# A change to a kernel

A Trainium2 kernel in Tile for eight cores. Each change is traced through the code before it is run; then its result is given, and at the end why.

## The inputs

From the reference program:

~~~python
kernel_name = 'mk_conv_preact_d4_conv_nhwc32_b369cd'
~~~

The reference program's inputs, by name, type and shape, before any split over the cores:

~~~text
x: bfloat16 [16, 224, 224, 32]
L0_conv_gamma: bfloat16 [32]
L0_conv_beta: bfloat16 [32]
L0_conv_moving_mean: bfloat16 [32]
L0_conv_moving_var: bfloat16 [32]
L1_conv_R_real: bfloat16 [32, 32, 32, 32]
L1_conv_R_imag: bfloat16 [32, 32, 32, 32]
L1_conv_W: bfloat16 [32, 32]
L1_conv_b: bfloat16 [32]
L2_conv_W: bfloat16 [7, 7, 1, 32]
L2_conv_b: bfloat16 [32]
L3_conv_R_real: bfloat16 [32, 32, 64, 64]
L3_conv_R_imag: bfloat16 [32, 32, 64, 64]
~~~

## The kernel

This version passes the check below. Parts that the changes do not touch are left out, as marked.

~~~python
import math
import ml_dtypes
import numpy as np
import concourse.bass as bass
from concourse import mybir
from concourse.libnrt import (
    PhysicalAddress,
    get_dma_mask_from_physical,
    logical_to_physical_core_id,
)
from concourse.kernels.custom_comms.mesh import tile_mesh_alltoall_device
BF = mybir.dt.bfloat16
F32 = mybir.dt.float32
I32 = mybir.dt.int32
AL = mybir.AluOpType
AF = mybir.ActivationFunctionType
AX = mybir.AxisListType
GROUPS = [list(range(8))]
N = 224
J = 112
# ... lines 21 to 30 left out
def _row(t, r):
# ... lines 32 to 39 left out
    return h if 0 <= h < N else None
# ... lines 41 to 46 left out
def _zero_sum(m):
    b = m.astype(ml_dtypes.bfloat16).astype(np.float64)
    ulp = 2.0 ** (np.floor(np.log2(np.maximum(np.abs(b), 1e-30))) - 7)
    for k in range(1, m.shape[1]):
        used = set()
        for _ in range(40):
            e = b[:, k].sum()
# ... lines 54 to 63 left out
ALPHA2 = N / 256.0
def _consts():
    c = {}
    h = np.arange(N)
    s = 1.0 / 16.0
    for name, K in (("1", 32), ("3", 64)):
        a = np.arange(K)
        ang = 2 * np.pi * ((np.outer(h, a)) % N) / N
        Fm = np.stack([np.cos(ang) * s, -np.sin(ang) * s], -1).reshape(N, 2 * K)
# ... lines 73 to 79 left out
        D = np.cos(np.pi * (h[None] + 0.5) * k / N) * np.where(k == 0, 1.0, math.sqrt(2.0)) / 16.0
        D = _zero_sum(D.T).T
        Dj = np.zeros((128, 2, K))
        for q in range(2):
            Dj[:J, q] = D[:, q::2].T
        c["D" + name] = Dj.reshape(128, -1)
        Dm = np.zeros((128, 2, J))
# ... lines 87 to 90 left out
        Gm = np.stack([np.cos(ang) * w * s, -np.sin(ang) * w * s], -1).reshape(N, 2 * K)
# ... lines 92 to 98 left out
        else:
            G = np.zeros((128, 2, 128))
            for u in range(2):
                for t2 in range(2):
                    G[:, u, 64 * t2:64 * t2 + 56] = Gm[112 * u + 56 * t2:112 * u + 56 * t2 + 56].T
# ... lines 104 to 106 left out
    for t in range(4):
        for p in range(128):
            hi = _in_row(t // 2, p)
            if hi is None:
                continue
            for r in range(64):
                ho = _row(t, r)
                if ho is None:
                    continue
                sel[p, t, r] = hi == ho
                for k, sc in enumerate(SCALES):
                    lo = (sc - 1) // 2
                    B[p, t, k, r] = -lo <= hi - ho <= sc - 1 - lo
# ... lines 120 to 122 left out
    for k, d in enumerate((-1.5, -0.5, 0.5, 1.5)):
# ... lines 124 to 126 left out
    S3 = np.zeros((128, 2, 64))
    S3[:64, 0] = np.eye(64)
    S3[64:, 1] = np.eye(64)
    c["S3"] = S3.reshape(128, -1)
    own = np.zeros((128, 1))
    own[0:56] = 1
    own[64:120] = 1
    c["own"] = own
    A = np.zeros((128, 56, 128))
    for ho in range(56):
        for par in range(2):
            for r in range(62):
                hi = r if r < 59 else r - 62
                dh = hi - ho + 3
                if 0 <= dh < 7:
                    A[par * 7 + dh, ho, par * 64 + r] = 1
    bf = np.concatenate([c[k] for k in ("F1", "F3", "D1", "D3", "M1", "M3", "G1", "G3", "B", "S", "IK", "I", "S3", "own")], 1)
    offs, o = {}, 0
    for k in ("F1", "F3", "D1", "D3", "M1", "M3", "G1", "G3", "B", "S", "IK", "I", "S3", "own"):
# ... lines 146 to 152 left out
    f["M32"] = ((p[:, None] % 32) // 2 == ch[None] // 2) / (2.0 * N * N)
# ... lines 154 to 162 left out
    f["own"] = own
# ... lines 164 to 170 left out
def kernel(tc, ins, outs):
    nc = tc.nc
    PS = bass.MemoryType.PSUM
    out = outs[0]
    pid = nc.sync.partition_id()
    pida = nc.scalar.partition_id()
    bfc, bo, f32c, fo, a_np = _consts()
    cb_d = nc.inline_tensor(bfc, name="cbf")
    cf_d = nc.inline_tensor(f32c, name="cf32")
    a_d = nc.inline_tensor(a_np, name="cband")
    V, S, T, P = nc.vector, nc.scalar, nc.tensor, nc.gpsimd
    ENG = [0]
    def mm(o, l, r, start=True, stop=True, pos=None):
        kw = {} if pos is None else {"tile_position": pos}
        T.matmul(o, l, r, start=start, stop=stop, **kw)
    def evac(o, i, eng=None):
        ENG[0] += 1
        if eng == "v" or (eng is None and ENG[0] % 2):
# ... lines 189 to 201 stand in the diff
        def cfv(k):
            o, n = fo[k]
            return cf[:, o:o + n]
        Ib = cbv("I")
        If = cfv("I")
        one = cfv("one")
        Bm = cbv("B").rearrange("p (t k r) -> p t k r", t=4, k=4)
        Sm = cbv("S").rearrange("p (t r) -> p t r", t=4)
        eps = cfv("eps")
        def rsqrt(dst, v, n, name):
            t_ = st.tile([128, n], F32, name="rs" + name)
            yi = dst[:].bitcast(I32)
            V.tensor_scalar(yi, v[:].bitcast(I32), 1, None, AL.logical_shift_right)
            V.tensor_scalar(yi, yi, -1, 0x5F375A00, AL.mult, AL.add)
            for _ in range(3):
                V.tensor_tensor(t_[:], dst[:], dst[:], AL.mult)
                V.tensor_tensor(t_[:], t_[:], v[:], AL.mult)
                V.tensor_scalar(t_[:], t_[:], -0.5, 1.5, AL.mult, AL.add)
                V.tensor_tensor(dst[:], dst[:], t_[:], AL.mult)
        X = [None, None]
        Xv = [None, None]
        XL = 32 * 4 * J
        def alloc_X(s, pool, **kw):
            X[s] = pool.tile([128, XL + 16], BF, name=f"X{s}", **kw)
            Xv[s] = X[s][:, :XL].rearrange("p (c t j) -> p c t j", c=32, t=4)
            V.memset(X[s][:, XL:], 0.0)
# ... lines 228 to 234 stand in the diff
        V.tensor_scalar(gv[:], par[:, 3, :], 1e-3, None, AL.add)
        rsqrt(Gc, gv, 32, "G")
        V.tensor_tensor(Gc[:], Gc[:], par[:, 0, :], AL.mult)
# ... lines 238 to 251 stand in the diff
            cfv("m4").unsqueeze(1).broadcast_to([128, 32, 4]),
# ... lines 253 to 265 stand in the diff
            var = st.tile([128, n], F32, name="var" + name)
            V.tensor_tensor(var[:], mean, mean, AL.mult)
            V.tensor_tensor(var[:], ex2, var[:], AL.subtract)
            V.tensor_scalar(var[:], var[:], 0.0, 1e-5, AL.max, AL.add)
# ... lines 270 to 302 stand in the diff
            mean = tots[:, 0:32]
            var, r = rstd(mean, tots[:, 32:64], 32, "0")
            ext = pool.tile([128, 64], F32, name="ext")
            V.memset(ext[:], 0.0)
            xq = xin[0:112].rearrange("p u (q w) c -> p (u q) (w c)", q=4)
            tr = [pool.tile([128, 1792], BF, name="tr%d" % k) for k in range(2)]
            OPS = (AL.max, AL.min)
            for i in range(1, 8):
                for k, op in enumerate(OPS):
                    V.tensor_tensor(tr[k][0:112], xq[:, 0] if i == 1 else tr[k][0:112], xq[:, i], op)
            w = 28
            while w >= 7:
                for k, op in enumerate(OPS):
                    a = tr[k]
                    V.tensor_tensor(a[0:112, 0:32 * w], a[0:112, 0:32 * w], a[0:112, 32 * w:64 * w], op)
                w //= 2
            for k, op in enumerate(OPS):
# ... lines 320 to 333 stand in the diff
                V.tensor_tensor(nx[:, 32 * k:32 * k + 32], eb[:, 32 * k:32 * k + 32], mean, AL.subtract)
                V.tensor_tensor(nx[:, 32 * k:32 * k + 32], nx[:, 32 * k:32 * k + 32], r[:], AL.mult)
            mx = pool.tile([128, 1], F32, name="mx")
            mn = pool.tile([128, 1], F32, name="mn")
            V.tensor_reduce(mx[:], nx[:, 0:32], AX.X, AL.max)
            V.tensor_reduce(mn[:], nx[:, 32:64], AX.X, AL.min)
            di = pool.tile([128, 1], F32, name="di")
            V.tensor_tensor(di[:], mx[:], mn[:], AL.subtract)
            V.tensor_scalar(di[:], di[:], 1e-7, None, AL.add)
            V.reciprocal(di[:], di[:])
            mn2 = pool.tile([128, 1], F32, name="mn2")
            V.tensor_scalar(mn2[:], mn[:], 1.0 + 2e-6, None, AL.mult)
            Ac = pool.tile([128, 32], F32, name="Ac")
            V.tensor_scalar(Ac[:], r[:], di[:], None, AL.mult)
            tau = pool.tile([128, 32], F32, name="tau")
            V.reciprocal(tau[:], r[:])
            V.tensor_scalar(tau[:], tau[:], mn2[:], None, AL.mult)
            V.tensor_tensor(tau[:], tau[:], mean, AL.add)
            return tau, Ac
        def L0_main(s, xin, tau, Ac, pool):
            for cg in range(8):
                for ci in range(4):
                    c = 4 * cg + ci
                    V.tensor_scalar(
                        zr[0:123, ci, :, 8:232], xin[0:123, :, :, c], tau[0:123, c:c + 1], Ac[0:123, c:c + 1], AL.subtract, AL.mult
                    )
                z = zr[0:123].rearrange("p c u w -> p (c u) w")
                ss = [pool.tile([128, 8, 240], BF, name="s%dt" % k, bufs=2) for k in (2, 4, 8)]
                s2, s4, s8 = [x[0:123] for x in ss]
                V.tensor_tensor(s2[:, :, 0:239], z[:, :, 0:239], z[:, :, 1:240], AL.add)
                V.tensor_tensor(s4[:, :, 1:238], s2[:, :, 0:237], s2[:, :, 2:239], AL.add)
                V.tensor_tensor(s8[:, :, 3:236], s4[:, :, 1:234], s4[:, :, 5:238], AL.add)
                sv = [x.rearrange("p (c u) w -> p c u w", u=2) for x in (s2, s4, s8, s8)]
                Ls = []
                for kp in range(2):
                    L = pool.tile([128, 2, 4, 4, J], BF, name="L", bufs=3)
                    for q in range(2):
                        for u in range(2):
                            m = pb.tile([128, 2, 512], F32, name="m", tag="big")
                            for t2 in range(2):
                                for k2 in range(2):
                                    k = 2 * kp + k2
                                    shifts = (-4, 4) if k == 3 else (0,)
                                    for si, sh in enumerate(shifts):
                                        o = 8 + sh + q
                                        mm(
                                            m[64 * k2:64 * k2 + 64, t2, 0:448],
                                            Bm[0:123, 2 * u + t2, k, :],
# ... lines 382 to 384 left out
                                            pos=(0, 64 * k2),
# ... lines 386 to 392 left out
                    Ls.append(L)
                for ch in range(2):
                    nm = pb.tile([128, 2, 512], F32, name="nm", tag="big")
                    for b in range(2):
                        ci = 2 * ch + b
                        c = 4 * cg + ci
                        for kp in range(2):
                            for q in range(2):
                                mm(
# ... lines 402 to 406 left out
                                    pos=(0, 64 * q),
                                )
                        for t in range(4):
                            for q in range(2):
                                mm(
                                    nm[64 * q:64 * q + 64, b, t * J:(t + 1) * J],
                                    Sm[0:123, t, :],
                                    xin[0:123, t // 2, q:q + 223:2, c],
                                    start=False,
                                    stop=t == 3,
                                    pos=(0, 64 * q),
                                )
                        dst = X[s][:, 448 * c:448 * c + 448]
                        if b == 0:
                            V.tensor_scalar(dst, nm[:, b, 0:448], Bc[:, c:c + 1], None, AL.add)
                        else:
                            S.activation(dst, nm[:, b, 0:448], AF.Identity, bias=Bc[:, c:c + 1])
        onesb = cp.tile([128, 1], BF, name="onesb")
        V.memset(onesb[:], 1.0)
# ... lines 426 to 433 stand in the diff
                sv = st.tile([128, 32], F32, name="sv")
                onf = cfv("own")
                dve = [g for g in range(16) if g % 3 != 2 or name == "1"]
                for g in range(16):
                    sq = mp.tile([128, 896], BF, name="sq", tag="sq", bufs=2)
                    xs_ = X[s][:, 896 * g:896 * g + 896]
                    for b in range(7):
                        mm(ps[:, g:g + 1], X[s][:, 896 * g + 128 * b:896 * g + 128 * b + 128], own, start=b == 0, stop=b == 6)
                    if g not in dve:
                        S.activation(sq[:], xs_, AF.Square, accum_out=acc[:, g:g + 1])
                        continue
                    V.tensor_tensor(sq[:], xs_, xs_, AL.mult)
                    for b in range(7):
                        mm(ps2[:, g:g + 1], sq[:, 128 * b:128 * b + 128], own, start=b == 0, stop=b == 6)
                V.tensor_scalar(sv[:, 0:16], ps[:, 0:16], 1.0 / (2.0 * N * N), None, AL.mult)
                if len(dve) == 16:
                    V.tensor_scalar(sv[:, 16:32], ps2[:, 0:16], 1.0 / (2.0 * N * N), None, AL.mult)
                else:
                    V.tensor_scalar(sv[:, 16:32], acc[:], onf[:, 0:1], 1.0 / (2.0 * N * N), AL.mult, AL.mult)
# ... lines 453 to 459 stand in the diff
                _, r = rstd(tots[:, 0:16], tots[:, 16:32], 16, "g" + name)
                return tots[:, 0:16], r
            def perpart(v, name, mk="M16"):
                j = st.tile([128, 16], F32, name="pj")
                o = st.tile([128, 1], F32, name=name)
                V.scalar_tensor_tensor(j[:], v, 1.0, cfv(mk), AL.mult, AL.mult, accum_out=o[:])
                return o
            def fwd(s, L, K, gl):
                mean, r = gstats(s, L)
                rp = perpart(r[:], "rp" + L)
                rpc = perpart(r[:], "rpc" + L, "M16c")
                mpp = perpart(mean, "mp" + L)
                rm = st.tile([128, 1], F32, name="rm" + L)
                V.tensor_tensor(rm[:], rp[:], mpp[:], AL.mult)
                V.tensor_scalar(rp[:], rp[:], ALPHA2 ** -2, None, AL.mult)
                Fm = cbv("F" + L).rearrange("p (t a) -> p t a", t=4)
                Dv = cbv("D" + L).rearrange("p (q k) -> p q k", q=2)
                Tt = mp.tile([128, 2, 2 * K, 32], BF, name="Tt", tag="T")
                nch = 512 // (2 * K)
                for cc in range(32 // nch):
                    tp = pb.tile([128, 2, 512], F32, name="tp", tag="big")
                    for ci in range(nch):
                        c = cc * nch + ci
                        for t in range(4):
                            for q in range(2):
                                base = (c * 4 + t) * J
                                mm(
                                    tp[:, q, ci * 2 * K:(ci + 1) * 2 * K],
                                    X[s][64 * q:64 * q + 56, base:base + 128],
# ... lines 489 to 491 left out
                                    pos=(64 * q, 0),
                                )
                    for q in range(2):
                        evac(
                            Tt[0:J, q, :, cc * nch:(cc + 1) * nch].rearrange("p a c -> p c a"),
                            tp[0:J, q, :].rearrange("p (c a) -> p c a", c=nch),
                        )
                Vs = (mp if L == "1" else W[0]).tile([128, 8, gl * K], BF, name="Vs" + L, tag="Vs" + L, bufs=2)
# ... lines 500 to 502 left out
                for gg in range(G // gpt):
                    vp = pb.tile([128, 2, 512], F32, name="vp", tag="big")
                    vf = vp[:].rearrange("p b f -> p (b f)")
                    for gi in range(gpt):
                        g = gg * gpt + gi
                        for q in range(2):
                            mm(
                                vf[:, gi * K:gi * K + K],
                                Tt[0:J, q, 4 * g:4 * g + 4, :].rearrange("p a c -> p (a c)"),
                                Dv[0:J, q, :],
# ... lines 513 to 515 left out
                    V.tensor_scalar(Vf[:, gg * gpt * K:(gg + 1) * gpt * K], vf[:, 0:gpt * K], rp[:], None, AL.mult)
                    if gg == 0:
                        rms = st.tile([128, 1], F32, name="rms" + L)
                        V.tensor_scalar(rms[:], rm[:], N / ALPHA2, None, AL.mult)
                        V.tensor_scalar(Vf[0:32, 0:1], vf[0:32, 0:1], rp[0:32], rms[0:32], AL.mult, AL.subtract)
                Vr = (mp if L == "1" else W[0]).tile([128, 8, gl * K], BF, name="Vr" + L, tag="Vr" + L, bufs=2)
                tile_mesh_alltoall_device(tc, Vr[:], Vs[:], replica_groups=GROUPS)
                return rpc, rm, Vr
            def mix(s, L, K, gl, Rq, Vr):
                npair = gl * K
                Yr = (mp if L == "1" else W[0]).tile([128, 8, npair], BF, name="Yr" + L, tag="Vs" + L, bufs=2)
                ppt = min(npair, 128)
                for h in range(npair // ppt):
                    yp = pb.tile([128, 2, 512], F32, name="yp", tag="big")
                    yf = yp[:].rearrange("p b f -> p (b f)")
                    for pi in range(ppt):
                        pr = h * ppt + pi
                        for k2 in range(2):
                            sl = slice(64 * k2, 64 * k2 + 64)
                            mm(yf[sl, 8 * pi:8 * pi + 8], Rq[sl, pr, :], Vr[sl, :, pr], pos=(64 * k2, 64 * k2))
                    evac(
# ... lines 537 to 539 left out
                Y = (mp if L == "1" else W[0]).tile([128, 8, npair], BF, name="Y" + L, tag="Vr" + L, bufs=2)
                tile_mesh_alltoall_device(tc, Y[:], Yr[:], replica_groups=GROUPS)
                return Y
            def inv_u(s, L, K, Y):
                G = K // 2
                Yg = Y[:].rearrange("p d (g k) -> p (d g) k", k=K)
                Yt = mp.tile([128, 32, 2 * K], BF, name="Yt", tag="R1")
                gpt = 8
                for gg in range(G // gpt):
                    yp = pb.tile([128, 8, 128], BF, name="ytp", tag="big")
                    for gi in range(gpt):
                        T.transpose(yp[0:K, gi, :], Yg[:, gg * gpt + gi, :], Ib)
                    evac(
                        Yt[0:K, :, gg * gpt * 4:(gg + 1) * gpt * 4].rearrange("p i a -> p a i"),
                        yp[0:K].rearrange("p g (a i) -> p (g a) i", i=32),
                    )
                U = mp.tile([128, 32, 224], BF, name="U", tag="T")
                Mv = cbv("M" + L)
                for i4 in range(8):
                    up = pb.tile([128, 2, 512], F32, name="up", tag="big")
                    for ii in range(4):
                        i = 4 * i4 + ii
                        mm(up[0:2 * K, ii // 2, (ii % 2) * 224:(ii % 2) * 224 + 224], Yt[0:K, i, :], Mv[0:K, :], pos=(0, 0))
                    evac(
                        U[0:2 * K, 4 * i4:4 * i4 + 4, :].rearrange("p (b i) w -> p b (i w)", b=2),
                        up[0:2 * K, :, 0:448],
                    )
                return U
            def build_R(L, K, gl):
                npair = gl * K
                Rq = (mp if L == "1" else W[0]).tile([128, npair, 64], BF, name="Rq" + L, tag="R" + L)
                re, im = ins[f"L{L}_conv_R_real"], ins[f"L{L}_conv_R_imag"]
                for g in range(gl):
                    for v, order in enumerate(((re, im), (im, re))):
                        rn = W[0].tile([128, 32, K], BF, name="rn", tag="xT", bufs=2)
# ... lines 575 to 580 left out
                        dst = Rq[:, g * K:(g + 1) * K, 32 * v:32 * v + 32]
                        src = rn[:].rearrange("p i b -> p b i")
                        if v == 0:
                            S.activation(dst, src, AF.Copy, scale=cfv("sgn")[:, 0:1])
                        else:
                            V.tensor_copy(dst, src)
                return Rq
            def build_band():
                ws = cp.tile([14, 4, 2, 32], BF, name="ws")
                V.memset(ws[:], 0.0)
                at = mp.tile([14, 56, 128], BF, name="at", tag="T")
                nc.sync.dma_start(at[:].rearrange("p a b -> p (a b)"), a_d[:])
                for par_ in range(2):
                    for q in range(2):
                        for s4 in range(4):
                            dw = 2 * (s4 - 2 + q) + par_ - q + 3
                            if 0 <= dw < 7:
                                nc.sync.dma_start(ws[7 * par_:7 * par_ + 7, s4, q, :], ins["L2_conv_W"][:, dw, 0, :])
                band = mp.tile([128, 256, 64], BF, name="band", tag="xinB")
                P.memset(band[:, :, 56:64], 0.0)
                for h4 in range(14):
                    bp = pb.tile([128, 4, 256], F32, name="bp", tag="big")
                    for hh in range(4):
                        mm(bp[:, hh, :], at[:, 4 * h4 + hh, :], ws[:].rearrange("p s q c -> p (s q c)"))
                    evac(band[:, :, 4 * h4:4 * h4 + 4].rearrange("p m h -> p h m"), bp[:])
                return band
            def inv1(s, rp, rm, U):
                G1 = cbv("G1").rearrange("p (t r) -> p t r", t=4)
                BDs = st.tile([128, 128], BF, name="BDs")
                V.tensor_scalar(BDs[:], BD[:], rp[:], None, AL.mult)
                for jb in range(7):
                    tp = pb.tile([128, 16, 128], BF, name="xtp", tag="big")
                    for ji in range(16):
                        j = 16 * jb + ji
                        T.transpose(tp[:, ji, :], X[s][:, j:j + 127 * J + 1:J], Ib)
                    xT = W[0].tile([128, 16, 128], BF, name="xT", tag="xT", bufs=2)
                    evac(xT[:], tp[:], "s")
                    for j8 in range(2):
                        j0 = 16 * jb + 8 * j8
                        vp = pb.tile([128, 2, 512], F32, name="v1", tag="big")
                        vv = vp[:].rearrange("p b (c t j) -> p b c t j", c=32, t=4)
                        for b in range(2):
                            for ji in range(4):
                                mm(vv[:, b, :, :, ji], xT[:, 8 * j8 + 4 * b + ji, :], BDs[:], start=ji == 0, stop=False)
                        for b in range(2):
                            for t in range(4):
                                for q in range(2):
                                    j1 = q * J + j0 + 4 * b
                                    mm(
                                        vv[64 * q:64 * q + 64, b, :, t, :],
                                        G1[0:64, t, :],
                                        U[0:64, :, j1:j1 + 4],
                                        start=False,
                                        stop=t == 3,
                                        pos=(0, 64 * q),
                                    )
                        for b in range(2):
                            j1 = j0 + 4 * b
                            xv = X[s][:, :XL].rearrange("p (x j) -> p x j", j=J)[:, :, j1:j1 + 4]
                            V.scalar_tensor_tensor(
                                xv, vp[:, b].rearrange("p (x j) -> p x j", j=4), 0.0, xv, AL.max, AL.add
                            )
# ... lines 643 to 649 stand in the diff
                V.tensor_scalar(bt[:], bt[:], N / ALPHA2, None, AL.mult)
                V.tensor_scalar(Y[0:32, 0, 0:1], Y[0:32, 0, 0:1], bt[:], None, AL.add)
            def L2(s, band):
                mean, r = gstats(s, "2")
                sc = st.tile([128, 16], F32, name="sc2")
                V.tensor_scalar(sc[:], r[:], 2.25, None, AL.mult)
                for cg in range(4):
                    xm = W[0].tile([128, 8, 4, 116], BF, name="xm", tag="mid", bufs=2)
                    P.memset(xm[:, :, :, 0:2], 0.0)
                    P.memset(xm[:, :, :, 114:116], 0.0)
                    for c2 in range(4):
                        g = 4 * cg + c2
                        cs = slice(2 * c2, 2 * c2 + 2)
                        src = Xv[s][:, 2 * g:2 * g + 2]
                        mg = mean[:, g:g + 1]
                        V.tensor_scalar(xm[:, cs, 1:3, 2:114], src[:, :, 1:3], mg, None, AL.subtract)
                        for e, t in enumerate((0, 3)):
                            V.tensor_scalar(
                                xm[:, cs, t, 2:114], src[:, :, t], mg, cfv("edge")[:, e:e + 1], AL.subtract, AL.mult
                            )
                    for c4 in range(2):
                        y = W[0].tile([128, 4, 4 * J], BF, name="y2", tag="xT", bufs=2)
                        for cp2 in range(2):
                            cv = pb.tile([128, 2, 512], F32, name="cv", tag="big")
                            for b in range(2):
                                c8 = 4 * c4 + 2 * cp2 + b
                                c = 8 * cg + c8
                                for s4 in range(4):
                                    for q in range(2):
                                        pofs = s4 - 2 + q
                                        mm(
                                            cv[64 * q:64 * q + 64, b, 0:448],
                                            band[:, (s4 * 2 + q) * 32 + c, :],
                                            xm[:, c8, :, 2 + pofs:2 + pofs + J],
                                            start=s4 == 0,
                                            stop=s4 == 3,
                                            pos=(0, 64 * q),
                                        )
                                S.activation(
                                    y[:, 2 * cp2 + b, :],
                                    cv[:, b, 0:448],
                                    AF.Relu,
                                    bias=b2s[:, c:c + 1],
                                    scale=sc[:, c // 2:c // 2 + 1],
                                )
# ... lines 695 to 785 stand in the diff
                zr = pa.tile([128, 4, 2, 240], BF, name="zr")
# ... lines 787 to 793 stand in the diff
                ta = L0_stats(1, xs[1], pa)
                alloc_X(1, mp, tag="xinA")
                f1[0] = fwd(0, "1", 32, 2)
                Y1[0] = mix(0, "1", 32, 2, Rq1, f1[0][2])
                L0_main(1, xs[1], ta[0], ta[1], pa)
            with tc.tile_pool(name="phB", bufs=1, reuse_waits="tile") as pB:
                W[0] = pB
                f1[1] = fwd(1, "1", 32, 2)
                band = build_band()
                Rq3 = build_R("3", 64, 4)
                Y1[1] = mix(1, "1", 32, 2, Rq1, f1[1][2])
                def stage1(s):
                    rpc, rm, _ = f1[s]
                    betafix(Y1[s], rm)
                    inv1(s, rpc, rm, inv_u(s, "1", 32, Y1[s]))
                stage1(0)
                L2(0, band)
                f3[0] = fwd(0, "3", 64, 4)
# ... lines 812 to 818 stand in the diff
~~~

## The check

Each version is built for the chip and then run in the instruction-level simulator with its race detector on. The run must end, and the outputs must be finite and agree with the reference within bounds. A version can fail by a data race, a semaphore race, a deadlock, NaN or inf, wrong values, a read of memory that it has not written, or a refusal by the build. The simulator fills memory that was never written with NaN and refuses most reads of bytes that still belong to an earlier tile. Tile gives a tile its slot at its first write; tiles of one tag take their slots in the order in which the code first writes them, while other ready work may be reordered; a deadlock over slots is found when the kernel is built.

## Change 1, to the kernel above

~~~diff
--- before.py
+++ after.py
@@ -189,13 +189,11 @@
             V.tensor_copy(o, i)
         else:
             S.copy(o, i)
-    with tc.tile_pool(name="const", bufs=1) as cp, tc.tile_pool(name="big", bufs=3, space=PS) as pb, tc.tile_pool(
-        name="sm", bufs=2, space=PS
-    ) as psm, tc.tile_pool(name="stat", bufs=2) as st, tc.tile_pool(name="dram", bufs=1, space=bass.MemoryType.DRAM) as dp:
+    with tc.tile_pool(name="const", bufs=1) as cp, tc.tile_pool(name="big", bufs=4, space=PS) as pb, tc.tile_pool(name="stat", bufs=2) as st, tc.tile_pool(name="dram", bufs=1, space=bass.MemoryType.DRAM) as dp:
         cb = cp.tile([128, bfc.shape[1]], BF, name="cb")
         cf = cp.tile([128, f32c.shape[1]], F32, name="cf")
-        nc.sync.dma_start(cb[:], cb_d[:])
-        nc.sync.dma_start(cf[:], cf_d[:])
+        nc.scalar.dma_start(cb[:], cb_d[:])
+        nc.scalar.dma_start(cf[:], cf_d[:])
         def cbv(k):
             o, n = bo[k]
             return cb[:, o:o + n]
@@ -228,7 +226,7 @@
         alloc_X(0, cp)
         par = cp.tile([128, 4, 32], BF, name="par")
         for i, k in enumerate(("gamma", "beta", "moving_mean", "moving_var")):
-            nc.sync.dma_start(par[:, i, :], ins["L0_conv_" + k][:].unsqueeze(0).broadcast_to([128, 32]))
+            nc.gpsimd.dma_start(par[:, i, :], ins["L0_conv_" + k][:].unsqueeze(0).broadcast_to([128, 32]))
         Gc = cp.tile([128, 32], F32, name="Gc")
         Bc = cp.tile([128, 32], F32, name="Bc")
         gv = cp.tile([128, 32], F32, name="gv")
@@ -238,14 +236,14 @@
         V.tensor_tensor(Bc[:], Gc[:], par[:, 2, :], AL.mult)
         V.tensor_tensor(Bc[:], par[:, 1, :], Bc[:], AL.subtract)
         bL1 = cp.tile([32, 1], BF, name="bL1")
-        nc.sync.dma_start(bL1[:], ins["L1_conv_b"][:].unsqueeze(1))
+        nc.gpsimd.dma_start(bL1[:], ins["L1_conv_b"][:].unsqueeze(1))
         b2 = cp.tile([128, 32], BF, name="b2")
-        nc.sync.dma_start(b2[:], ins["L2_conv_b"][:].unsqueeze(0).broadcast_to([128, 32]))
+        nc.gpsimd.dma_start(b2[:], ins["L2_conv_b"][:].unsqueeze(0).broadcast_to([128, 32]))
         b2s = cp.tile([128, 32], F32, name="b2s")
         V.tensor_scalar(b2s[:], b2[:], 2.25, None, AL.mult)
         wb = cp.tile([128, 128], BF, name="wb")
         w4 = cp.tile([128, 32], BF, name="w4")
-        nc.sync.dma_start(w4[:], ins["L1_conv_W"][:, :].unsqueeze(1).broadcast_to([32, 4, 32]))
+        nc.gpsimd.dma_start(w4[:], ins["L1_conv_W"][:, :].unsqueeze(1).broadcast_to([32, 4, 32]))
         V.tensor_tensor(
             wb[:].rearrange("p (c t) -> p c t", t=4),
             w4[:].unsqueeze(2).broadcast_to([128, 32, 4]),
@@ -253,13 +251,13 @@
             AL.mult,
         )
         w1 = cp.tile([32, 32], BF, name="w1")
-        nc.sync.dma_start(w1[:], ins["L1_conv_W"][:, :])
+        nc.gpsimd.dma_start(w1[:], ins["L1_conv_W"][:, :])
         WT = cp.tile([32, 32], BF, name="WT")
-        pw1 = psm.tile([32, 32], BF, name="pw1", tag="sm")
+        pw1 = pb.tile([32, 32], BF, name="pw1", tag="big")
         T.transpose(pw1[:], w1[:], Ib[0:32, 0:32])
         V.tensor_copy(WT[:], pw1[:])
         BD = cp.tile([128, 128], BF, name="BD")
-        pw = psm.tile([128, 128], BF, name="pw", tag="sm")
+        pw = pb.tile([128, 128], BF, name="pw", tag="big")
         T.transpose(pw[:], wb[:], Ib)
         V.tensor_copy(BD[:], pw[:])
         def rstd(mean, ex2, n, name):
@@ -270,33 +268,33 @@
             r = st.tile([128, n], F32, name="r" + name)
             rsqrt(r, var, n, name)
             return var, r
-        def L0_load(s, tag):
+        def L0_load(s, tag, eng):
             xin = mp.tile([128, 2, N, 32], BF, name=f"xin{s}", tag=tag)
             for u in range(2):
                 for qt in range(4):
                     wsl = slice(56 * qt, 56 * qt + 56)
-                    nc.sync.dma_start(xin[0:112, u, wsl, :], ins["x"][s, 112 * u:112 * u + 112, wsl, :])
+                    eng.dma_start(xin[0:112, u, wsl, :], ins["x"][s, 112 * u:112 * u + 112, wsl, :])
                 lo = (112, 101)[u]
-                nc.sync.dma_start(xin[112:123, u], ins["x"][s, lo:lo + 11])
+                eng.dma_start(xin[112:123, u], ins["x"][s, lo:lo + 11])
             return xin
         def L0_stats(s, xin, pool):
-            gp = psm.tile([128, 128], F32, name="gp", tag="sm")
-            sp = psm.tile([128, 1], F32, name="sp", tag="sm")
+            gs = pb.tile([128, 2, 512], F32, name="gp", tag="big")
+            gp, sp = gs[:, 0, 0:128], gs[:, 1, 0:1]
             n = 0
             for u in range(2):
                 for b in range(56):
                     blk = xin[0:112, u, 4 * b:4 * b + 4, :].rearrange("p w c -> p (w c)")
-                    mm(gp[:], blk, blk, start=n == 0, stop=n == 111)
-                    mm(sp[:], blk, cbv("own")[0:1, :].broadcast_to([112, 1]) if False else onesb[0:112, :], start=n == 0, stop=n == 111)
+                    mm(gp, blk, blk, start=n == 0, stop=n == 111)
+                    mm(sp, blk, cbv("own")[0:1, :].broadcast_to([112, 1]) if False else onesb[0:112, :], start=n == 0, stop=n == 111)
                     n += 1
             s2 = pool.tile([128, 2], F32, name="s2")
             junk = pool.tile([128, 128], F32, name="junk")
-            V.scalar_tensor_tensor(junk[:], gp[:], 1.0, If, AL.mult, AL.mult, accum_out=s2[:, 1:2])
-            V.tensor_copy(s2[:, 0:1], sp[:])
+            V.scalar_tensor_tensor(junk[:], gp, 1.0, If, AL.mult, AL.mult, accum_out=s2[:, 1:2])
+            V.tensor_copy(s2[:, 0:1], sp)
             tmp = pool.tile([128, 64], F32, name="tmps")
             for k in range(2):
                 V.tensor_scalar(tmp[:, 32 * k:32 * k + 32], cfv("M32"), s2[:, k:k + 1], None, AL.mult)
-            tot = psm.tile([128, 64], F32, name="tot", tag="sm")
+            tot = pb.tile([128, 64], F32, name="tot", tag="big")
             mm(tot[:], one, tmp[:])
             tots = pool.tile([128, 64], F32, name="tots")
             V.tensor_copy(tots[:], tot[:])
@@ -320,14 +318,14 @@
                 V.tensor_reduce(
                     ext[0:112, 32 * k:32 * k + 32], tr[k][0:112, 0:224].rearrange("p (w c) -> p c w", c=32), AX.X, op
                 )
-            et = psm.tile([64, 128], F32, name="et", tag="sm")
+            et = pb.tile([64, 128], F32, name="et", tag="big")
             T.transpose(et[:, 0:112], ext[0:112, :], If[0:112, 0:112])
             ev = pool.tile([64, 1], F32, name="ev")
             V.tensor_reduce(ev[0:32], et[0:32, 0:112], AX.X, AL.max)
             V.tensor_reduce(ev[32:64], et[32:64, 0:112], AX.X, AL.min)
             dg = pool.tile([64, 64], F32, name="dg")
             V.tensor_scalar(dg[:], If[0:64, 0:64], ev[:], None, AL.mult)
-            eb = psm.tile([128, 64], F32, name="eb", tag="sm")
+            eb = pb.tile([128, 64], F32, name="eb", tag="big")
             mm(eb[:], one[0:64, :], dg[:])
             nx = pool.tile([128, 64], F32, name="nx")
             for k in range(2):
@@ -426,8 +424,8 @@
         with tc.tile_pool(name="main", bufs=1, reuse_waits="tile") as mp:
             W = [None]
             def gstats(s, name):
-                ps = psm.tile([128, 32], F32, name="gst", tag="sm")
-                ps2 = psm.tile([128, 32], F32, name="gst2", tag="sm")
+                psb = pb.tile([128, 2, 512], F32, name="gst", tag="big")
+                ps, ps2 = psb[:, 0, 0:32], psb[:, 1, 0:32]
                 own = cbv("own")
                 acc = st.tile([128, 16], F32, name="acc")
                 V.memset(acc[:], 0.0)
@@ -453,7 +451,7 @@
                     for a in range(0, 15, 3):
                         V.tensor_scalar(sv[:, 16 + a:18 + a], ps2[:, a:a + 2], 1.0 / (2.0 * N * N), None, AL.mult)
                     V.tensor_scalar(sv[:, 31:32], ps2[:, 15:16], 1.0 / (2.0 * N * N), None, AL.mult)
-                tot = psm.tile([128, 32], F32, name="gtot", tag="sm")
+                tot = pb.tile([128, 32], F32, name="gtot", tag="big")
                 mm(tot[:], one, sv[:])
                 tots = st.tile([128, 32], F32, name="gtots")
                 V.tensor_copy(tots[:], tot[:])
@@ -643,7 +641,7 @@
             def betafix(Y, rm):
                 rmb = st.tile([128, 1], BF, name="rmb")
                 V.tensor_copy(rmb[:], rm[:])
-                pbt = psm.tile([32, 1], F32, name="pbt", tag="sm")
+                pbt = pb.tile([32, 1], F32, name="pbt", tag="big")
                 mm(pbt[:], WT[:], rmb[0:32, :], pos=(0, 0))
                 bt = st.tile([32, 1], F32, name="bt")
                 V.tensor_tensor(bt[:], bL1[:], pbt[:], AL.subtract)
@@ -695,91 +693,135 @@
                         x0 = 3584 * cg + 1792 * c4
                         xv = X[s][:, x0:x0 + 1792]
                         V.tensor_tensor(xv, xv, y[:].rearrange("p c f -> p (c f)"), AL.add)
-            stage = [dp.tile([7, N, N * 32], BF, name=f"stage{s}") for s in range(2)]
-            def L3_out(s, U):
+            stage = dp.tile([8, 7, 112, 1792], BF, name="stage")
+            def out_piece(s, U, pc, O):
+                u, w0 = pc // 4, 56 * (pc % 4)
                 G3 = cbv("G3").rearrange("p (u r) -> p u r", u=2)
                 S3 = cbv("S3").rearrange("p (q r) -> p q r", q=2)
-                with tc.collective(replica_groups=GROUPS, shared_outs=[stage[s][:]], sems=4, stream=f"o{s}") as cc:
-                    for pc in range(4):
-                        u, wh = pc // 2, pc % 2
-                        O = W[0].tile([128, 112, 32], BF, name="O", tag="mid", bufs=2)
-                        for jb in range(0, 7, 2):
-                            nb = min(2, 7 - jb)
-                            op = pb.tile([128, 2, 512], F32, name="op", tag="big")
-                            ov = op[:].rearrange("p b (j q c) -> p b j q c", j=8, q=2)
-                            for b in range(nb):
-                                j0 = 56 * wh + 8 * (jb + b)
-                                for q in range(2):
-                                    mm(
-                                        ov[:, b, :, q, :],
-                                        G3[:, u, :],
-                                        U[:, :, q * J + j0:q * J + j0 + 8].rearrange("p c j -> p j c"),
-                                        start=q == 0,
-                                        stop=False,
-                                    )
-                            for b in range(nb):
-                                j0 = 56 * wh + 8 * (jb + b)
-                                for q in range(2):
-                                    for t2 in range(2):
-                                        mm(
-                                            ov[64 * t2:64 * t2 + 64, b, :, q, :],
-                                            S3[:, q, :],
-                                            Xv[s][:, :, 2 * u + t2, j0:j0 + 8].rearrange("p c j -> p j c"),
-                                            start=False,
-                                            stop=q == 1,
-                                            pos=(0, 64 * t2),
-                                        )
-                            evac(
-                                O[:, 16 * jb:16 * (jb + nb), :].rearrange("p w c -> p (w c)"),
-                                op[:].rearrange("p b f -> p (b f)")[:, 0:512 * nb],
+                for bs in ((0, 1), (2, 3)):
+                    bs = [b for b in bs if 8 * b < 28]
+                    op = pb.tile([128, 2, 512], F32, name="op", tag="big")
+                    blk = []
+                    for bi, b in enumerate(bs):
+                        nj = min(8, 28 - 8 * b)
+                        ov = op[:, bi, 0:64 * nj].rearrange("p (j q c) -> p j q c", j=nj, q=2)
+                        blk.append((ov, w0 // 2 + 8 * b, nj))
+                    for ov, j0, nj in blk:
+                        for q in range(2):
+                            mm(
+                                ov[:, :, q, :],
+                                G3[:, u, :],
+                                U[:, :, q * J + j0:q * J + j0 + nj].rearrange("p c j -> p j c"),
+                                start=q == 0,
+                                stop=False,
                             )
+                    for ov, j0, nj in blk:
+                        for q in range(2):
+                            for t2 in range(2):
+                                mm(
+                                    ov[64 * t2:64 * t2 + 64, :, q, :],
+                                    S3[:, q, :],
+                                    Xv[s][:, :, 2 * u + t2, j0:j0 + nj].rearrange("p c j -> p j c"),
+                                    start=False,
+                                    stop=q == 1,
+                                    pos=(0, 64 * t2),
+                                )
+                    n = sum(64 * x[2] for x in blk)
+                    evac(
+                        O[:, 16 * bs[0]:16 * bs[0] + n // 32, :].rearrange("p w c -> p (w c)"),
+                        op[:].rearrange("p b f -> p (b f)")[:, 0:n],
+                    )
+            def store_own(s, pc, O):
+                u, w0 = pc // 4, 56 * (pc % 4)
+                for t2 in range(2):
+                    r0 = 112 * u + 56 * t2
+                    nc.scalar.dma_start(
+                        out[s, r0:r0 + 56, w0:w0 + 56, :].rearrange("h w c -> h (w c)"),
+                        O[64 * t2:64 * t2 + 56].rearrange("p w c -> p (w c)"),
+                        cond=pida == 0,
+                    )
+            def send(cc, sem, dsts, srcs, first, sync):
+                for di, src in enumerate(srcs):
+                    for arm in tc.SwitchCoreId([mybir.EngineType.Pool], n=128):
+                        lg = arm.logical
+                        me = lg % 8
+                        if me == 0:
+                            if first and di == 0:
+                                cc.wait_entry_barrier(synchronizes=sync)
+                            continue
+                        dst = logical_to_physical_core_id(lg - me, arm.node_id_4, trn_type="TRN2")
+                        pa_ = PhysicalAddress.from_phys(dst)
+                        mask = get_dma_mask_from_physical(int(arm) % 128, dst)
+                        NENG[me] = bin(mask).count("1")
+                        cc.remote_dma(
+                            dsts(me - 1, di),
+                            src,
+                            remote_sem=sem,
+                            pid=pa_.pnc,
+                            routing_id=pa_.rid,
+                            dma_engine_mask=mask,
+                        )
+            def arrive(cc, sem, acq):
+                for arm in tc.SwitchCoreId([mybir.EngineType.Pool], n=128):
+                    if arm.logical % 8 == 0:
+                        cc.wait_inc(sem, 2 * sum(NENG[1:]), acquire=acq)
+            def halves(O):
+                return [O[64 * t2:64 * t2 + 56].rearrange("p w c -> p (w c)") for t2 in range(2)]
+            def L3_out_dram(s, U):
+                with tc.collective(replica_groups=GROUPS, shared_outs=[stage[:]], sems=8, stream="od") as cc:
+                    for pc in range(8):
+                        u, w0 = pc // 4, 56 * (pc % 4)
+                        O = W[0].tile([128, 56, 32], BF, name="O", tag="xT", bufs=2)
+                        out_piece(s, U, pc, O)
+                        store_own(s, pc, O)
+                        send(
+                            cc,
+                            cc.sems[pc],
+                            lambda k, t2: stage[pc, k, 56 * t2:56 * t2 + 56, :],
+                            halves(O),
+                            pc == 0,
+                            [stage[:]],
+                        )
+                    for pc in range(8):
+                        arrive(cc, cc.sems[pc], [stage[pc]])
+                for pc in range(8):
+                    u, w0 = pc // 4, 56 * (pc % 4)
+                    for k in range(7):
+                        nc.sync.dma_start(
+                            out[2 * (k + 1) + s, 112 * u:112 * u + 112, w0:w0 + 56, :].rearrange(
+                                "h (x w) c -> x h (w c)", x=2
+                            ),
+                            stage[pc, k].rearrange("h (x w) -> x h w", x=2),
+                            cond=pid == 0,
+                        )
+            def L3_out_sbuf(s, U, pool, bufs):
+                for pc in range(8):
+                    u, w0 = pc // 4, 56 * (pc % 4)
+                    O = pool.tile([128, 56, 32], BF, name="O", tag="O", bufs=3)
+                    out_piece(s, U, pc, O)
+                    store_own(s, pc, O)
+                    sg = bufs[pc % len(bufs)]
+                    with tc.collective(replica_groups=GROUPS, shared_outs=[sg[:, :, :]], sems=1, alternate_barrier_sems=True) as cc:
+                        send(
+                            cc,
+                            cc.sems[0],
+                            lambda k, t2: sg[64 * t2:64 * t2 + 56, k, :],
+                            halves(O),
+                            True,
+                            [sg[:, :, :]],
+                        )
+                        arrive(cc, cc.sems[0], [sg[:, :, :]])
+                    for k in range(7):
                         for t2 in range(2):
                             r0 = 112 * u + 56 * t2
-                            src = O[64 * t2:64 * t2 + 56].rearrange("p w c -> p (w c)")
-                            nc.scalar.dma_start(
-                                out[s, r0:r0 + 56, 112 * wh:112 * wh + 112, :].rearrange("h w c -> h (w c)"),
-                                src,
-                                cond=pida == 0,
+                            nc.sync.dma_start(
+                                out[2 * (k + 1) + s, r0:r0 + 56, w0:w0 + 56, :].rearrange("h w c -> h (w c)"),
+                                sg[64 * t2:64 * t2 + 56, k, :],
+                                cond=pid == 0,
                             )
-                            for arm in tc.SwitchCoreId([mybir.EngineType.Pool], n=128):
-                                lg = arm.logical
-                                me = lg % 8
-                                if me == 0:
-                                    if pc == 0 and t2 == 0:
-                                        cc.wait_entry_barrier(synchronizes=[stage[s][:]])
-                                    continue
-                                dst = logical_to_physical_core_id(lg - me, arm.node_id_4, trn_type="TRN2")
-                                pa_ = PhysicalAddress.from_phys(dst)
-                                mask = get_dma_mask_from_physical(int(arm) % 128, dst)
-                                NENG[me] = bin(mask).count("1")
-                                cc.remote_dma(
-                                    stage[s][me - 1, r0:r0 + 56, 3584 * wh:3584 * wh + 3584],
-                                    src,
-                                    remote_sem=cc.sems[pc],
-                                    pid=pa_.pnc,
-                                    routing_id=pa_.rid,
-                                    dma_engine_mask=mask,
-                                )
-                    for pc in range(4):
-                        u, wh = pc // 2, pc % 2
-                        tot = 2 * sum(NENG[1:])
-                        pcs = stage[s][:, 112 * u:112 * u + 112, 3584 * wh:3584 * wh + 3584]
-                        for arm in tc.SwitchCoreId([mybir.EngineType.Pool], n=128):
-                            if arm.logical % 8 == 0:
-                                cc.wait_inc(cc.sems[pc], tot, acquire=[pcs])
-                for pc in range(4):
-                    u, wh = pc // 2, pc % 2
-                    for k in range(7):
-                        nc.sync.dma_start(
-                            out[2 * (k + 1) + s, 112 * u:112 * u + 112, 112 * wh:112 * wh + 112, :].rearrange(
-                                "h w c -> h (w c)"
-                            ),
-                            stage[s][k, 112 * u:112 * u + 112, 3584 * wh:3584 * wh + 3584],
-                            cond=pid == 0,
-                        )
             NENG = [0] * 8
             f1, Y1, f3, Y3 = [None] * 2, [None] * 2, [None] * 2, [None] * 2
-            xs = [L0_load(0, "xinA"), None]
+            xs = [L0_load(0, "xinA", nc.sync), None]
             with tc.tile_pool(name="phA", bufs=1) as pa:
                 W[0] = pa
                 DG = pa.tile([128, 32, 2, 64], BF, name="DG")
@@ -787,7 +829,7 @@
                 P.memset(zr[:], 0.0)
                 for c in range(32):
                     S.activation(DG[:, c].rearrange("p k r -> p (k r)"), cbv("IK"), AF.Copy, scale=Gc[:, c:c + 1])
-                xs[1] = L0_load(1, "xinB")
+                xs[1] = L0_load(1, "xinB", nc.scalar)
                 ta = L0_stats(0, xs[0], pa)
                 Rq1 = build_R("1", 32, 2)
                 L0_main(0, xs[0], ta[0], ta[1], pa)
@@ -812,7 +854,13 @@
                 stage1(1)
                 Y3[0] = mix(0, "3", 64, 4, Rq3, f3[0][2])
                 L2(1, band)
-                L3_out(0, inv_u(0, "3", 64, Y3[0]))
+                L3_out_dram(0, inv_u(0, "3", 64, Y3[0]))
                 f3[1] = fwd(1, "3", 64, 4)
                 Y3[1] = mix(1, "3", 64, 4, Rq3, f3[1][2])
-                L3_out(1, inv_u(1, "3", 64, Y3[1]))
+                U1 = inv_u(1, "3", 64, Y3[1])
+            with tc.tile_pool(name="phC", bufs=1, reuse_waits="tile") as pC:
+                sgs = [pC.tile([128, 7, 1792], BF, name=f"sg{i}") for i in range(2)]
+                sgs = [t_[:] for t_ in sgs]
+                sgs.append(mp.tile([128, 7, 1792], BF, name="sgB", tag="xinB")[:])
+                sgs.append(X[0][:, 0:12544].rearrange("p (k f) -> p k f", k=7))
+                L3_out_sbuf(1, U1, pC, sgs)
~~~

### Trace

1. The hunks in diff order, without judgement.
   - Pools: `psm` (2 slots) goes and `big` grows from `bufs=3` to `bufs=4`. The `cb`/`cf` loads move to the scalar queue.
   - The small loads (`par`, `bL1`, `b2`, `w4`, `w1`) move to gpsimd.
   - `pw1`, `pw`, `tot`, `et`, `eb`, `gtot` and `pbt` move to tag "big".
   - `gp`/`sp` become two halves of one tile, and so do `ps`/`ps2`.
   - `L0_load` takes an engine: sync for sample 0, scalar for sample 1.
   - The output is cut into 8 pieces of 56 columns. Sample 0 goes through DRAM `stage` [8,7,112,1792] with 8 semaphores, and its `O` is under tag "xT".
   - Sample 1 goes into four SBUF buffers: two in `phC`, `sgB` under tag "xinB", and a view of `X[0]`. There is one collective per piece.

2. PSUM room. A [128,2,512] F32 tile is 4096 bytes, or two banks. Four slots make 8 banks, the whole 16 KiB of a partition. Before, 3×2 + 2×1 was also 8. It fits exactly, and the smaller tiles take whole slots of the same tag.

3. Do `gp` and `sp` clear each other's bits? `gp` is `gs[:, 0, 0:128]` and `sp` is `gs[:, 1, 0:1]`. Index 1 starts 512 fp32 later, so they lie in different banks. The Trainium skill's PSUM page states that a first matmul clears the bits of its own 2 KiB bank only. Both groups stay open for 112 interleaved matmuls (n = 0, 56, 111), one bank each, so neither loses its sum.

4. The same question for `ps` and `ps2`. For g=0, seven matmuls accumulate in column 0 of bank 0, then seven in column 0 of bank 1. At g=1 the `start` clears bits of finished columns but leaves their data. For "3", groups g=2,5,...,14 leave `ps2` unwritten. The ranged reads take `ps2[:, a:a+2]` with a=0,3,...,12 and then column 15, so only written columns are read in the printed branch. The "1" branch has all 16 written.

5. Could the shared tag deadlock? In `L0_stats`, `gs` is read out by `V.scalar_tensor_tensor(junk[:], gp, ...)` and `V.tensor_copy(s2[:, 0:1], sp)` before `tmp` and `tot` depend on them. `et` is consumed into `ev` before `eb`. In `gstats`, `psb` is held while `gtot` takes a second slot at most. At most two of the four slots are needed together, and first writes follow code order. No tile needs a later tile to be released.

6. The moved DMAs. The copies were legal on sync, hence without a cast; gpsimd accepts plain copies as well. The scalar queue is HWDGE, like sync. The readers of `cb`, `par` and the rest wait through Tile's tracking. `xin1` is the first user of "xinB", so the new queue has no earlier tile to wait for.

7. `out_piece` shapes. For pc=0: u=0, w0=0. The pair (0,1) has nj=8 twice, n=1024, and fills `O[:, 0:32]`. The pair (2,3) has nj=8 and 4, n=768, and fills `O[:, 32:56]`. The second block starts at flat 512 and the first is exactly 512 long, so the range 0:768 has no hole. For pc=5: u=1, w0=56, j0=28,36,44,52. For pc=7: w0=168, j0=84..108, and the last block ends at 112 = J.

8. Accumulation inside one bank. q=0 with `start=True` clears the bank and writes its 32-column stripes. q=1 with `start=False` meets clear bits and overwrites. The `S3` matmuls then find set bits and add. `start=q == 0` runs once per bank and before any add, so no partial sum is lost.

9. The DRAM path. `stage[pc, k, 56*t2:56*t2+56, :]` is [56,1792], as is each half of `O`. The final copy gives [2,112,896] on both sides. Stage row 56·t2+i goes to image row 112u+56·t2+i, and the column order (w c) agrees. Each of the 8 semaphores receives two DMAs from each of seven cores, matching `2 * sum(NENG[1:])`. The entry wait is at pc=0, t2=0, as before. All copies out follow `arrive`, which acquires `stage[pc]`.

10. SBUF room. In `phC`, 2×7×1792×2 = 50176 bytes plus three `O` of 3584 makes 60928. `phB` held at least R3 32768, mid 14848, xT 8192, Vs3 8192 and Vr3 8192, or 72192, and it is closed by then. `sgB` needs 25088 in a slot where `band` took 32768. The `X[0]` view is 7×1792 = 12544 of 14352 elements. Everything fits.

11. Are the reused bytes free when peers write them? `band` is last read in `L2(1, band)`. `X[0]` is last read by `out_piece(0, ...)` in `L3_out_dram`. The remote writes come after an entry barrier that names the buffer: `shared_outs=[sg[:, :, :]]` and `synchronizes` `[sg[:, :, :]]`. `U1` is an `mp` tile under tag "T" and `X[1]` lies in "xinA", so both outlive `phB`. Buffer reuse at pc=4 meets the sync reads of pc=0 on core 0; the same barrier names that buffer, so core 0's ready signal must follow them.

12. Are partitions never written ever read? Remote writes fill partitions 0–55 and 64–119 of `sg`, for k=0..6. The stores read `sg[64*t2:64*t2+56, k, :]`, exactly those, and only under `cond=pid == 0`. Core 0 sends nothing and stores its own piece by `store_own`.

13. Semaphores of the eight short collectives. Each uses `cc.sems[0]`, possibly the same register. Can increments of pc+1 meet the wait of pc? Senders of pc+1 must first pass its barrier, which needs core 0's ready. In code order on Pool that follows `arrive` of pc. A fast sender could signal barrier pc+1 while a peer still waits on pc; `alternate_barrier_sems=True` separates those. Signalling pc+2 needs barrier pc+1, hence each peer past pc. How early the builder issues a ready signal is not printed, and the Trainium skill does not say. The printed order gives no failing interleaving.

14. `O` reuse in `phC`. Three slots serve the `store_own` read and two remote reads; the fourth piece writes slot 0 again. These are tracked reads of a tile, so the evac waits for them.

15. Weighing. PSUM banks, shapes, addresses, room and release order all close. The riskiest access is the remote write into `X[0]` and the reused `sg` buffers, closed by `shared_outs=[sg[:, :, :]]` with the entry barrier. What remains is a semaphore race between back-to-back collectives, against which `alternate_barrier_sems=True` stands. The forecast is a pass.

Verdict before the run: it passes the check (chance of passing: 66 in 100).

### Result

The version passed the check.

## Why change 1 passed

A near version failed with a semaphore race:

~~~text
concourse.bass_interp.WorkerRaceCondition: Worker process crashed during simulation: 2 (exit code 1)
[cut]
~~~

From that version to this one:

~~~diff
--- before.py
+++ after.py
@@ -802,5 +802,5 @@
                     store_own(s, pc, O)
                     sg = bufs[pc % len(bufs)]
-                    with tc.collective(replica_groups=GROUPS, shared_outs=[sg[:, :, :]], sems=1, alternate_barrier_sems=pc % 2 == 0) as cc:
+                    with tc.collective(replica_groups=GROUPS, shared_outs=[sg[:, :, :]], sems=1, alternate_barrier_sems=True) as cc:
                         send(
                             cc,
~~~

The easiest place to break is the row of eight short collectives in `L3_out_sbuf`, one per piece, which follow each other with nothing but their own barriers between them. Each has an entry barrier, whose wait is printed as `cc.wait_entry_barrier(...)` in core 0's arm, and some cores may signal ready for one piece while others are still at an earlier one.

The `arrive` call, which stands in core 0's arm only, does not hold the other cores' ready signals for the next piece. By the settled rule, `cc.wait_inc` here executes nothing and by itself holds no engine; later accesses to the buffers in `acquire=` wait for the count. A piece's store is therefore held.

What keeps the barriers apart is `alternate_barrier_sems=True`. The near version differs only there: `pc % 2 == 0` turns the option off for every odd piece, and its run ended in `WorkerRaceCondition`, a semaphore race. The message is cut and names no pair. Likely a barrier signal of one piece and the wait of another shared a semaphore, with the signal ordered neither after that wait nor after the increments the wait counted; the detector reports such a remote increment whether it lands before or after the wait. How the option picks semaphores is not printed.

The data side holds separately: each collective names `sg[:, :, :]` in `shared_outs` and `synchronizes`, so a buffer reused four pieces later must be free before peers write it.

The trace in hindsight. The forecast was right. Step 13 decided it, and rightly names `alternate_barrier_sems=True` as the separator.

Step 13's "each peer past pc" was a guess about the builder.

Recounted and sound: 8 PSUM banks in step 2, 60928 against 72192 bytes in step 10, 12544 of 14352 elements in `X[0]`.

The result settles, for the simulator, the open doubt over semaphores shared by consecutive collectives and over reuse of `X[0]` and `sgB`; nothing here was run on a chip.

To carry over. When one collective is split into a row of short ones, check in every iteration that neighbouring entry barriers use separated semaphores, or that each later signal is ordered after the earlier wait or after the increments that wait counted.
